# A change to a kernel

A Trainium2 kernel in raw Bass. Each change is traced through the code before it is run; then its result is given, and at the end why.

## The inputs

The reference program's inputs, by name, type and shape:

~~~text
x: float32 [4, 512, 512]
fside_BxSxS_0: float32 [4, 512, 512]
cond_512: float32 [4, 128]
L0_cond_w: float32 [512]
L0_cond_u: float32 [512]
L0_attn_Wq: float32 [512, 512]
L0_attn_Wk: float32 [512, 512]
L0_attn_Wv: float32 [512, 512]
L0_attn_Wg: float32 [512, 512]
L0_attn_Wo: float32 [512, 512]
L0_attn_gamma: float32 [512]
L0_attn_beta: float32 [512]
L0_cond2_w: float32 [512]
L0_cond2_u: float32 [512]
L0_ffn_gate_weight: float32 [16, 512]
L0_ffn_e_score_correction_bias: float32 [16]
L0_ffn_gate_proj: float32 [16, 352, 512]
L0_ffn_up_proj: float32 [16, 352, 512]
L0_ffn_down_proj: float32 [16, 512, 352]
L0_ffn_shared_gate_w: float32 [704, 512]
L0_ffn_shared_up_w: float32 [704, 512]
L0_ffn_shared_down_w: float32 [512, 704]
L1_cond_w: float32 [512]
L1_cond_u: float32 [512]
L1_attn_W_in: float32 [2192, 512]
L1_attn_W_theta: float32 [32, 512]
L1_attn_W_lambda: float32 [16, 512]
L1_attn_W_out: float32 [512, 1024]
L1_attn_B_bias: float32 [1, 64]
L1_attn_C_bias: float32 [1, 64]
L1_attn_A_log: float32 [16]
L1_attn_D_param: float32 [16]
L1_attn_dt_bias: float32 [16]
L1_cond2_w: float32 [512]
L1_cond2_u: float32 [512]
L1_ffn_gate_w: float32 [2048, 512]
L1_ffn_up_w: float32 [2048, 512]
L1_ffn_down_w: float32 [512, 2048]
~~~

## The kernel

This version passes the check below. Parts that the changes do not touch are left out, as marked.

~~~python
from contextlib import ExitStack
import concourse.bass as bass
from concourse import mybir
import numpy as np
F32 = mybir.dt.float32
F32R = mybir.dt.float32r
BF16 = mybir.dt.bfloat16
U32 = mybir.dt.uint32
ALU = mybir.AluOpType
ACT = mybir.ActivationFunctionType
AX = mybir.AxisListType
P = 128
NB, T, D = 4, 512, 512
NC = D // P
NT = T // P
LAYERS = 4
GH, GK = 16, 32
HPC = P // GK
NE, EI, NSH = 16, 352, 2
ST = -(-NSH * EI // P)
MT = ST + NE * EI // P
GUW, DW = 2 * NC * P, D
WSLOTS = 4
SH, SP_, SN = 16, 64, 64
DI = SH * SP_
FI = 2048
FB = FI // 512
QB = 32
MAGIC = 12582912.0
TWO_PI = (6.28125, float(np.float32(2 * np.pi - 6.28125)),
          2 * np.pi - 6.28125 - float(np.float32(2 * np.pi - 6.28125)))
class Event:
    def __init__(self, sem, per, unit=1, before=0):
        self.sem, self.per, self.unit, self.before = sem, per, unit, before
    def at(self, b, k):
        return (b * self.per + k + self.before) * self.unit
def constant_table():
# ... lines 38 to 62 left out
    parts["low16"] = np.tile(np.tril(np.ones((NE, NE)), -1).reshape(1, -1), (P, 1))
    parts["low4"] = np.tile(np.tril(np.ones((4, 4)), -1).reshape(1, -1), (P, 1))
    parts["eps"] = np.tile(np.array([[1e-5, 1.1920929e-07, 1.0, 0.0]]), (P, 1))
    at, n = {}, 0
    for k, v in parts.items():
        at[k] = (n, v.shape[1])
        n += v.shape[1]
    return at, np.concatenate(list(parts.values()), 1).astype(np.float32)
def value_selectors():
    selv = np.zeros((P, GK, HPC, GK), np.float32)
    for h in range(HPC):
        for v in range(GK):
            selv[h * GK + v, v, h, :] = 1.0
    return selv.reshape(P, -1)
def expert_rows():
    sel = np.zeros((3, NE, NE * EI), np.float32)
    for e in range(NE):
        sel[:, e, e * EI:(e + 1) * EI] = 1.0
    return sel.reshape(3 * NE, -1)
def build(nc, A, out, scratch_fq, scratch_mx):
    cat, ctab = constant_table()
    ctx = ExitStack()
    with ctx:
        def sb(name, cols, parts=P):
            return ctx.enter_context(nc.sbuf_tensor("sb_" + name, [parts, cols], F32))
        def ev(name, per, unit=1, before=0):
            return Event(ctx.enter_context(nc.semaphore(name)), per, unit, before)
        banks = [ctx.enter_context(nc.psum_tensor(f"bank{i}", [P, 512], F32)) for i in range(8)]
        def bank(i, rows=P):
            return banks[i][0:rows, :]
        passed = ctx.enter_context(nc.semaphore("passed"))
        def hold(eng):
            eng.sem_inc(passed, 1)
        const = sb("const", ctab.shape[1])
        def cst(name, rows=P):
            a, n = cat[name]
            return const[0:rows, a:a + n]
        eps_ln, eps_rms, one = (const[:, cat["eps"][0] + i:cat["eps"][0] + i + 1] for i in range(3))
        xT = sb("xT", NC * T)
        hT = sb("hT", NC * T)
        R = [sb(f"ratio{i}", NC * T) for i in range(LAYERS)]
        small = sb("small", 1024)
        pos = [0]
        def carve(n, parts=P):
            pos[0] += n
            return small[0:parts, pos[0] - n:pos[0]]
        wu = carve(LAYERS * 2 * NC)
        wu4 = wu.rearrange("p (l a c) -> p l a c", l=LAYERS, a=2)
        condT = carve(NB)
        tf = carve(NB)
        dscale = carve(NB)
        oscale = carve(NB + 1)
        dec0 = carve(LAYERS * NC)
        decay = carve((NB + 1) * LAYERS * NC)
        decay_b = carve(2 * LAYERS * NC)
        osc_b = carve(2)
        comb = carve(NT * NE)
# ... lines 120 to 132 left out
        WCOLS = 17408
        work = sb("work", WCOLS)
        def w(a, n, parts=P):
            assert a + n <= WCOLS, (a, n)
            return work[0:parts, a:a + n]
        RCOLS = 12288
        parts = ctx.enter_context(nc.sbuf_tensor("sb_parts", [P, RCOLS], F32R))
        selv_r = ctx.enter_context(nc.sbuf_tensor("sb_selv_r", [P, GK * P], F32R))
# ... lines 141 to 144 left out
        x_copied = ev("x_copied", 1)
        stored = ev("stored", 1, 16, 1)
        setup_pe = ev("setup_pe", 0)
        setup_act = ev("setup_act", 0)
        setup_dve = ev("setup_dve", 0)
        ld_f = [ev(f"ld_f{i}", 4, 16, 2) for i in range(2)]
        r_min = ev("r_min", 8, 1, 4)
        r_exp = ev("r_exp", 8, 1, 4)
        r_min2 = ev("r_min2", 8, 1, 4)
        r_exp2 = ev("r_exp2", 8, 1, 4)
        r_done = ev("r_done", 8, 1, 4)
        sig_ready = ev("sig_ready", LAYERS * NC)
        h_ready = ev("h_ready", LAYERS)
        x_ready = ev("x_ready", LAYERS * NC)
        prep_ld = [ev(f"prep_ld{i}", 0, 16) for i in range(4)]
        prep_v = ev("prep_v", 0)
        prep_q = ev("prep_q", 0)
        prep_t = ev("prep_t", 0)
        prep_c = ev("prep_c", 0)
        prep_st = [ev(f"prep_st{i}", 0, 16) for i in range(2)]
        ld_gw = ev("ld_gw", NC, 16)
        g_proj = ev("g_proj", NC)
        g_evac = ev("g_evac", NC)
        g_vlo = ev("g_vlo", NC)
        NS = NC * GK
# ... lines 170 to 173 left out
        NG = GK // 4
# ... lines 175 to 205 left out
        ld_sw = ev("ld_sw", 4, 16)
        ld_so = ev("ld_so", 2, 16)
        s_proj = ev("s_proj", 1)
        s_sq = ev("s_sq", 1)
# ... lines 210 to 240 left out
        s_st = ev("s_st", NT - 1)
        s_state = ev("s_state", NT - 1)
        s_gx = ev("s_gx", NT)
        s_dx = ev("s_dx", NT)
        s_xdec = ev("s_xdec", NT - 1)
        s_sdec = ev("s_sdec", NT - 1)
        s_y = ev("s_y", NT)
        s_yss = ev("s_yss", NT)
        s_yr = ev("s_yr", NT)
        s_yn = ev("s_yn", NT)
        s_tr = ev("s_tr", NT)
        s_ynT = ev("s_ynT", NT)
        s_out = ev("s_out", 1)
        ld_fw = [ev(f"ld_fw{s}", 2, 16) for s in range(2)]
        f_tx = ev("f_tx", NT)
        f_qx = ev("f_qx", NT)
        f_tq = ev("f_tq", NT)
        f_xT = ev("f_xT", NT)
        f_gate = ev("f_gate", NT * FB)
        f_mul = ev("f_mul", NT * FB)
        f_gu = ev("f_gu", NT * FB)
        f_silu = ev("f_silu", NT * FB)
        f_q = ev("f_q", NT * FB)
        f_tr = ev("f_tr", NT * FB)
        f_hT = ev("f_hT", NT * FB)
# ... lines 266 to 268 left out
        NSB, NPB = 3, 6
# ... lines 270 to 286 left out
        def split_slots(at, n):
            return [[parts[:, at + (2 * s + i) * n:at + (2 * s + i + 1) * n] for i in range(2)] for s in range(2)]
        guw = split_slots(0, GUW)
        dnw = split_slots(4096, DW)
# ... lines 291 to 294 left out
        fch = [w(13824 + s * T, T) for s in range(2)]
        def ch(ap, c):
            return ap[:, c * T:(c + 1) * T]
        block = ctx.enter_context(nc.Block())
        NIN, NQV = 4, 3
# ... lines 300 to 305 left out
        NFQ, NMX = 26, 48
        NPREP = NFQ + NMX
        wzx = big[:, 0:8192].rearrange("p (m c o) -> p m c o", m=4, c=NC)
        wout = big[:, 8192:12288].rearrange("p (m c o) -> p m c o", m=2, c=4)
        wm6 = w(14912, 1024).rearrange("p (c o) -> p c o", c=NC)
        ynT = w(0, 8 * T)
        ynT8 = ynT.rearrange("p (i t) -> p i t", i=8)
        xh = [w(4096 + k * 1024, 1024) for k in range(NT)]
        o = 8192
        Xd = w(o, 1024)
        Md = w(o + 1024, 1024).rearrange("p (s n) -> p s n", s=2)
        Xg = [w(o + 2048, 1024), w(14272, 1024)]
        Yt = [w(o + 3072, 1024), w(15296, 1024)]
        state = w(o + 4096, 1024, SN)
        tm = w(13312, NT * 3 * SH).rearrange("p (k a h) -> p k a h", k=NT, a=3)
        Btm = w(13504, NT * SN).rearrange("p (k n) -> p k n", k=NT)
        Gm = w(13760, NT * P).rearrange("p (k n) -> p k n", k=NT)
        Dx = w(16320, 1024)
# ... lines 324 to 350 left out
        def r3(ap, n):
            return ap.rearrange("p (a n) -> p a n", n=n)
        def store_prepared(sp, i):
            s = i % 2
            sp.wait_ge(prep_c.sem, i + 1)
            src = r3(pt_[s], P)
            if i < NFQ:
                dst = scratch_fq[i // 4][:, :, (i % 4) * P:(i % 4 + 1) * P]
            else:
                k = i - NFQ
                dst = scratch_mx[k // 12][(k // 4) % 3][:, :, (k % 4) * P:(k % 4 + 1) * P]
            sp.dma_start(dst, src).then_inc(prep_st[s].sem, 16)
        def load_f(sp, n, f_row):
            sp.dma_start(fch[n % 2], f_row[n % NC]).then_inc(ld_f[n % 2].sem, 16)
        f_next = A["fT"][1:NB + 1]
        x_next = A["xT"][1:NB + 1]
        @block.sync
        def _(sp):
            sp.sem_inc(stored.sem, 16)
            for dst, src in ((const[:, :], A["consts"]), (condT, A["condT"]),
                             (wu, A["wu"]), (gb, A["gb"]), (gwT, A["gwT"]),
                             (gate_bias, A["gate_bias"].rearrange("(a n) -> a n", a=1).to_broadcast([P, NE])),
                             (bcb, A["bc_bias"]), (alog, A["A_log"].rearrange("(a n) -> a n", n=1)),
                             (dtb, A["dt_bias"].rearrange("(a n) -> a n", n=1)),
                             (Dbc, A["D_param"].rearrange("(a n) -> a n", a=1).to_broadcast([P, SH]))):
                sp.dma_start(dst, src).then_inc(ld_const.sem, 16)
            load_f(sp, 4, A["fT"][0])
            load_f(sp, 5, A["fT"][0])
            for i in range(NPREP):
                s = i % NIN
                if i >= NIN:
                    sp.wait_ge(prep_q.sem, i - NIN + 1)
                sp.dma_start(pin[s], A["w_fq"][i] if i < NFQ else A["w_mx"][i - NFQ]).then_inc(prep_ld[s].sem, 16)
                if i >= 3:
                    store_prepared(sp, i - 3)
# ... lines 386 to 395 left out
            sp.dma_start(gw, A["w_qkvg"][0]).then_inc(ld_gw.sem, 16)
            sp.dma_start(r3(xnext, T), A["xT"][0]).then_inc(ld_x.sem, 16)
            with sp.Fori(0, NB) as b:
                sp.wait_ge(h_ready.sem, h_ready.at(b, 1))
                sp.dma_start(wo, A["wo"]).then_inc(ld_wo.sem, 16)
                for c in range(1, NC):
# ... lines 402 to 404 left out
                for j in range(MT):
# ... lines 406 to 419 left out
                    if j % 6 == 5 and 2 <= n < 8:
                        sp.wait_ge(r_done.sem, r_done.at(b, n - 1))
                        load_f(sp, n, A["fT"][b] if n < NC else f_next[b])
                sp.wait_ge(m_down.sem, m_down.at(b, MT))
                for m in (2, 3, 0, 1):
                    sp.dma_start(wzx[:, m, :, :], scratch_fq[m]).then_inc(ld_sw.sem, 16)
                for m in range(2):
                    sp.dma_start(wout[:, m, :, :], scratch_fq[4 + m]).then_inc(ld_so.sem, 16)
                for ib in range(FB):
                    s = ib % 2
                    if ib == 0:
                        sp.wait_ge(s_xz.sem, s_xz.at(b, NT * 4))
                    elif ib == 1:
                        sp.wait_ge(s_out.sem, s_out.at(b, 1))
                    else:
                        sp.wait_ge(f_down.sem, f_down.at(b, ib - 1))
                    sp.dma_start(fw[s], scratch_mx[ib].rearrange("m p c o -> p m c o")).then_inc(ld_fw[s].sem, 16)
                sp.dma_start(r3(xnext, T), x_next[b]).then_inc(ld_x.sem, 16)
                sp.wait_ge(f_gu.sem, f_gu.at(b, NT * FB))
                sp.dma_start(gw, A["w_qkvg"][0]).then_inc(ld_gw.sem, 16)
                sp.wait_ge(x_ready.sem, x_ready.at(b, LAYERS * NC))
                sp.dma_start(out[b], r3(xT[:, :], T)).then_inc(stored.sem, 16)
            sp.wait_ge(stored.sem, 16 * (NB + 1))
            sp.wait_ge(ld_x.sem, 16 * (NB + 1))
            sp.wait_ge(ld_gw.sem, 16 * (NB * NC + 1))
        @block.tensor
        def _(pe):
# ... lines 447 to 456 left out
            with pe.Fori(0, NB) as b:
                def project(m, k):
                    return pe.matmul(bank(m), gw[:, m, k, :], ch(hT, k), start=(k == 0), stop=(k == NC - 1))
                def chunk(c):
                    u = b * NC + c
# ... lines 462 to 486 left out
                def reduce_group(c, g):
                    u = b * NC + c
                    pe.wait_ge(g_prod.sem, u * GK + 4 * g + 5)
                    if g == 0:
                        pe.wait_ge(y_evac.sem, u + 1)
                        hold(pe)
                    red = cst("red")[:, (7 - g) * HPC:(15 - g) * HPC]
                    for j in range(4):
                        mm = pe.matmul(bank(4)[32 * j:32 * j + 32, :], red, Pb[(c * GK + 4 * g + j) % NPB],
                                       start=(g == 0), stop=(g == NG - 1))
                    mm.then_inc(g_red.sem, 1)
                pe.wait_ge(h_ready.sem, h_ready.at(b, 1))
                hold(pe)
                pe.wait_ge(ld_gw.sem, ld_gw.at(b, 1))
# ... lines 501 to 507 left out
                for k in range(NC):
                    mm = pe.matmul(bank(0), cst("avg_d"), ch(yT, k), start=(k == 0), stop=(k == NC - 1))
                mm.then_inc(ln_mean.sem, 1)
                pe.wait_ge(ln_sq.sem, ln_sq.at(b, 1))
# ... lines 512 to 520 left out
                mm.then_inc(o_done.sem, 1)
                pe.wait_ge(h_ready.sem, h_ready.at(b, 2))
                for t in range(NT):
                    for k in range(NC):
# ... lines 525 to 528 left out
                def three(dst, lhs, rhs, first, last):
                    pe.matmul(dst, lhs[0], rhs[0], start=first, stop=False)
                    pe.matmul(dst, lhs[0], rhs[1], start=False, stop=False)
                    return pe.matmul(dst, lhs[1], rhs[0], start=False, stop=last)
                def project_in(j, which, dst):
                    for k in range(NC):
                        a = (which * NC + k) * P
                        mm = three(dst, [x[:, a:a + P] for x in guw[j % 2]], [ch(x, k) for x in hsp],
                                   k == 0, k == NC - 1)
                    return mm
                def down(j):
                    pe.wait_ge(m_dlo.sem, m_dlo.at(b, j + 1))
                    pe.wait_ge(m_inter.sem, m_inter.at(b, j + 1))
                    for oc in range(NC):
                        mm = three(bank(oc), [x[:, oc * P:(oc + 1) * P] for x in dnw[j % 2]], isp[j % 2],
                                   j == 0, j == MT - 1)
                    mm.then_inc(m_down.sem, 1)
# ... lines 546 to 566 left out
                down(MT - 1)
                pe.wait_ge(h_ready.sem, h_ready.at(b, 3))
                pe.wait_ge(ld_sm.sem, ld_sm.at(b, 1))
                for i, (a, n) in enumerate(((0, 64), (64, 64), (128, 128))):
                    for k in range(NC):
                        mm = pe.matmul(bank(i, n), wm6[:, k, a:a + n], ch(hT, k), start=(k == 0), stop=(k == NC - 1))
                mm.then_inc(s_proj.sem, 1)
                pe.wait_ge(ld_sw.sem, ld_sw.at(b, 4))
                idn = cst("ident")
                for i in range(NT * 4):
# ... lines 577 to 608 left out
                    for kk in range(NC):
                        mm = pe.matmul(bank(6 + i % 2), ch(hT, kk)[:, k * P:(k + 1) * P], wzx[:, m, kk, :],
                                       start=(kk == 0), stop=(kk == NC - 1))
                    mm.then_inc(s_xz.sem, 1)
                pe.wait_ge(s_silu.sem, s_silu.at(b, NT * 4))
                pe.wait_ge(s_gm.sem, s_gm.at(b, 1))
                def cs_bcast(k, g):
                    for hh in range(4):
                        h = g * 4 + hh
                        mm = pe.matmul(bank(5 + g % 2)[:, hh * P:(hh + 1) * P], cst("selh", SH)[:, h * P:(h + 1) * P],
                                       cst_[:, k * P:(k + 1) * P], start=True, stop=True)
                    mm.then_inc(s_csb.sem, 1)
                def diagonal(k, g):
                    pe.wait_ge(s_m.sem, s_m.at(b, k * 4 + g + 1))
                    for hh in range(4):
                        h = g * 4 + hh
                        mm = pe.matmul(bank(h // 8)[:, (h % 8) * SP_:(h % 8 + 1) * SP_],
                                       Md[:, g % 2, hh * P:(hh + 1) * P],
                                       Xg[k % 2][:, h * SP_:(h + 1) * SP_], start=True, stop=True)
                    mm.then_inc((s_yd if g == 3 else s_mu).sem, 1)
                def y_transposes(k):
                    pe.wait_ge(s_yn.sem, s_yn.at(b, k + 1))
                    for i in range(8):
                        mm = pe.transpose(bank(2 + i // 4)[:, (i % 4) * P:(i % 4 + 1) * P],
                                          Yt[k % 2][:, i * P:(i + 1) * P], idn)
                    mm.then_inc(s_tr.sem, 1)
                for k in range(NT):
                    t = slice(k * P, (k + 1) * P)
                    if k:
                        pe.wait_ge(s_y.sem, s_y.at(b, k))
                    for h in range(2):
                        col = slice(h * 512, (h + 1) * 512)
                        mm = pe.matmul(bank(h), cst("shift"), xh[k][:, col], start=True, stop=(k == 0))
                        if k:
                            mm = pe.matmul(bank(h), cst("edge"), xh[k - 1][:, col], start=False, stop=True)
                    mm.then_inc(s_shift.sem, 1)
                    cs_bcast(k, 0)
                    cs_bcast(k, 1)
                    pe.wait_ge(s_diff.sem, s_diff.at(b, k * 4 + 1))
                    cs_bcast(k, 2)
                    pe.wait_ge(s_xg.sem, s_xg.at(b, k + 1))
                    diagonal(k, 0)
                    pe.wait_ge(s_diff.sem, s_diff.at(b, k * 4 + 2))
                    cs_bcast(k, 3)
                    diagonal(k, 1)
                    if k:
                        y_transposes(k - 1)
                    if k:
                        pe.wait_ge(s_ynT.sem, s_ynT.at(b, k))
                        pe.wait_ge(s_state.sem, s_state.at(b, k))
                    else:
                        pe.wait_ge(s_tmc.sem, s_tmc.at(b, 1))
                    for h in range(2):
                        mm = pe.matmul(bank(2 + h), BCn[:, 1, t], state[:, h * 512:(h + 1) * 512],
                                       start=True, stop=True)
                    mm.then_inc(s_yo.sem, 1)
                    diagonal(k, 2)
                    diagonal(k, 3)
                    if k < NT - 1:
                        pe.wait_ge(s_xdec.sem, s_xdec.at(b, k + 1))
                        for h in range(2):
                            mm = pe.matmul(bank(4 + 3 * h, SN), Btm[:, k, :], Xd[:, h * 512:(h + 1) * 512],
                                           start=True, stop=True)
                        mm.then_inc(s_st.sem, 1)
                pe.wait_ge(s_y.sem, s_y.at(b, NT))
                y_transposes(NT - 1)
                pe.wait_ge(ld_so.sem, ld_so.at(b, 2))
                pe.wait_ge(s_ynT.sem, s_ynT.at(b, NT))
                for oc in range(NC):
                    for i in range(8):
                        mm = pe.matmul(bank(oc), wout[:, i // 4, i % 4, oc * P:(oc + 1) * P], ch(ynT, i),
                                       start=(i == 0), stop=(i == 7))
                mm.then_inc(s_out.sem, 1)
                pe.wait_ge(h_ready.sem, h_ready.at(b, 4))
                def x_transpose(t):
                    if t:
                        pe.wait_ge(f_qx.sem, f_qx.at(b, t))
                    for c in range(NC):
                        mm = pe.transpose(bank(7)[:, c * P:(c + 1) * P], ch(hT, c)[:, t * P:(t + 1) * P], idn)
                    mm.then_inc(f_tx.sem, 1)
                def xq_transpose(t):
                    pe.wait_ge(f_qx.sem, f_qx.at(b, t + 1))
                    if t == 1:
                        pe.wait_ge(f_xT.sem, f_xT.at(b, 1))
                    elif t > 1:
                        pe.wait_ge(f_hT.sem, f_hT.at(b, t - 1))
                    for c in range(NC):
                        mm = pe.transpose(bank(6)[:, c * P:(c + 1) * P], fqx[t % 2][:, c * P:(c + 1) * P], idn)
                    mm.then_inc(f_tq.sem, 1)
                x_transpose(0)
                xq_transpose(0)
                x_transpose(1)
                def f_transposes(i):
                    pe.wait_ge(f_q.sem, f_q.at(b, i + 1))
                    if i < NT - 1:
                        pe.wait_ge(f_xT.sem, f_xT.at(b, i + 2))
                    else:
                        pe.wait_ge(f_hT.sem, f_hT.at(b, i))
                    for c in range(4):
                        mm = pe.transpose(bank(6)[:, c * P:(c + 1) * P], fq[i % 2][:, c * P:(c + 1) * P], idn)
                    mm.then_inc(f_tr.sem, 1)
                def f_downs(ib):
                    pe.wait_ge(f_hT.sem, f_hT.at(b, (ib + 1) * NT))
                    for oc in range(NC):
                        for i in range(4):
                            mm = pe.matmul(bank(oc), fw[ib % 2][:, 2, i, oc * P:(oc + 1) * P], hqT[ib % 2][:, i, :],
                                           start=(ib == 0 and i == 0), stop=(ib == FB - 1 and i == 3))
                    mm.then_inc(f_down.sem, 1)
# ... lines 717 to 744 left out
        def ratio_exps(act, b, n, second):
            if second:
                act.wait_ge(r_min2.sem, r_min2.at(b, n + 1))
                act.activation(eup[:, T:2 * T], fmin_u, ACT.Exp).then_inc(r_exp2.sem, 1)
            else:
                act.wait_ge(r_min.sem, r_min.at(b, n + 1))
                act.activation(ekp[:, T:2 * T], fmin_e, ACT.Exp)
                act.activation(eup[:, T:2 * T], fmin_u, ACT.Exp).then_inc(r_exp.sem, 1)
        @block.scalar
        def _(act):
            act.sem_inc(y_evac.sem, 1)
            act.wait_ge(setup_pe.sem, 1)
            act.activation(tf, bank(0)[:, 0:NB], ACT.Sigmoid)
            act.wait_ge(ld_const.sem, 16 * 10)
            act.activation(dec0.rearrange("p (l c) -> p l c", l=LAYERS), wu4[:, :, 0, :], ACT.Exp)
            act.activation(negA, alog, ACT.Exp)
            act.drain()
# ... lines 762 to 777 left out
            with act.Fori(0, NB) as b:
                def sigmoids(i, src):
                    for c in range(NC):
                        if i:
                            act.wait_ge(x_ready.sem, x_ready.at(b, (i - 1) * NC + c + 1))
                        act.activation(ch(hT, c), ch(src, c), ACT.Sigmoid).then_inc(sig_ready.sem, 1)
                act.wait_ge(ld_x.sem, ld_x.at(b, 0))
                sigmoids(0, xnext)
                act.wait_ge(stored.sem, stored.at(b, 0))
                act.activation(xT[:, :], xnext, ACT.Copy).then_inc(x_copied.sem, 1)
                def evacuate(c):
                    s = c % 2
                    act.wait_ge(g_proj.sem, g_proj.at(b, c + 1))
                    if c >= 2:
                        act.wait_ge(g_prod.sem, g_prod.at(b, (c - 1) * GK))
                    act.activation(vhi[s], bank(2), ACT.Copy)
                    act.activation(ag[s], bank(3), ACT.Sigmoid)
                    act.activation(kg[s], bank(1), ACT.Copy)
                    act.activation(qg[s], bank(0), ACT.Copy, scale=float(GK) ** -0.5).then_inc(g_evac.sem, 1)
                evacuate(0)
                for c in range(NC):
                    if c + 1 < NC:
                        evacuate(c + 1)
                    act.wait_ge(g_red.sem, g_red.at(b, (c + 1) * NG))
                    act.activation(ch(yT, c), bank(4), ACT.Copy).then_inc(y_evac.sem, 1)
                act.wait_ge(ln_cent.sem, ln_cent.at(b, 1))
                act.activation(ysq, yT, ACT.Square).then_inc(ln_sq.sem, 1)
# ... lines 805 to 807 left out
                def gu_hi(j):
                    act.wait_ge(ld_mw[j % WSLOTS].sem, ld_mw[j % WSLOTS].at(b, j // WSLOTS + 1))
                    if j >= 2:
                        act.wait_ge(m_up.sem, m_up.at(b, j - 1))
                    i = j - ST
                    if i >= 0:
                        act.wait_ge(ld_ms[i % WSLOTS].sem, ld_ms[i % WSLOTS].at(b, i // WSLOTS + 1))
                        act.activation(mselb[i % 2], msel[i % WSLOTS], ACT.Copy)
                    act.activation(guw[j % 2][0], mraw[j % WSLOTS][:, 0:GUW], ACT.Copy).then_inc(m_guhi.sem, 1)
                gu_hi(0)
                act.wait_ge(h_ready.sem, h_ready.at(b, 2))
                act.activation(hsp[0], hT[:, :], ACT.Copy).then_inc(m_hhi.sem, 1)
                act.wait_ge(m_logit.sem, m_logit.at(b, 1))
                act.activation(comb, bank(7)[:, 0:NT * NE], ACT.Sigmoid).then_inc(m_score.sem, 1)
                for j in range(MT):
                    act.wait_ge(m_gate.sem, m_gate.at(b, j + 1))
# ... lines 824 to 840 left out
                    act.activation(isp[j % 2][0], inter, ACT.Copy).then_inc(m_ihi.sem, 1)
                sigmoids(2, xT)
                act.wait_ge(s_proj.sem, s_proj.at(b, 1))
                act.activation(vt, bank(2)[64:64 + SH, :], ACT.Copy).then_inc(s_raw.sem, 1)
# ... lines 845 to 847 left out
                act.activation(th, bank(2, SN), ACT.Copy)
                act.activation(lamt, bank(2)[96:96 + SH, :], ACT.Sigmoid).then_inc(s_th.sem, 1)
                act.wait_ge(s_v.sem, s_v.at(b, 1))
                act.activation(nab, nab, ACT.Exp)
                act.drain()
                act.activation(nab, nab, ACT.Ln, bias=one[0:SH, :]).then_inc(s_ln.sem, 1)
                for i in range(NT * 4):
# ... lines 855 to 871 left out
                    if i % 4 < 2:
                        q = act.activation(xh[k][:, h * 512:(h + 1) * 512], bank(6 + h), ACT.Silu)
                    else:
                        q = act.activation(ynT8[:, 4 * h:4 * h + 4, k * P:(k + 1) * P], r3(bank(6 + h), P), ACT.Silu)
                    q.then_inc(s_silu.sem, 1)
                def decay_exp(k, g):
                    act.wait_ge(s_diff.sem, s_diff.at(b, k * 4 + g + 1))
                    act.activation(Md[:, g % 2, :], Md[:, g % 2, :], ACT.Exp).then_inc(s_exp.sem, 1)
                def normalise(k):
                    act.wait_ge(s_yr.sem, s_yr.at(b, k + 1))
                    act.activation(Yt[k % 2], Yt[k % 2], ACT.Copy, scale=ss[:, 2:3]).then_inc(s_yn.sem, 1)
                def y_evacuate(k):
                    act.wait_ge(s_tr.sem, s_tr.at(b, k + 1))
                    for i in range(2):
                        q = act.activation(ynT8[:, 4 * i:4 * i + 4, k * P:(k + 1) * P], r3(bank(2 + i), P), ACT.Copy)
                    q.then_inc(s_ynT.sem, 1)
                for k in range(NT):
                    decay_exp(k, 0)
                    if k:
                        normalise(k - 1)
                    decay_exp(k, 1)
                    decay_exp(k, 2)
                    if k:
                        y_evacuate(k - 1)
                    decay_exp(k, 3)
                    act.wait_ge(s_y.sem, s_y.at(b, k + 1))
                    act.activation(Dx, Yt[k % 2], ACT.Square, accum_out=ss[:, 0:1])
                    act.drain()
                    act.activation(ss[:, 1:2], ss[:, 0:1], ACT.Sqrt, bias=eps_rms, scale=1.0 / DI).then_inc(s_yss.sem, 1)
                normalise(NT - 1)
                y_evacuate(NT - 1)
                sigmoids(3, xT)
                for i in range(FB * NT + 1):
                    if i < NT:
                        act.wait_ge(f_tq.sem, f_tq.at(b, i + 1))
                        act.activation(xqT[:, :, i * P:(i + 1) * P], r3(bank(6), P), ACT.Copy).then_inc(f_xT.sem, 1)
                    if i < FB * NT:
                        act.wait_ge(f_gate.sem, f_gate.at(b, i + 1))
                        if i >= 2:
                            act.wait_ge(f_mul.sem, f_mul.at(b, i - 1))
                        act.activation(fs[i % 2], bank(4), ACT.Silu).then_inc(f_silu.sem, 1)
                    if i:
                        ib, t = (i - 1) // NT, (i - 1) % NT
                        act.wait_ge(f_tr.sem, f_tr.at(b, i))
# ... lines 916 to 920 left out
        def _(pool):
            pool.sem_inc(g_prod.sem, 1)
            for i in range(NPREP):
                s, v, src = i % 2, pv[i % NQV], pin[i % NIN]
                pool.wait_ge(prep_v.sem, i + 1)
                if i >= NFQ:
                    pool.tensor_tensor(v, v, pm[i % NQV], ALU.add)
                    pool.drain()
                    pool.tensor_tensor(v, v, pm[i % NQV], ALU.subtract)
                else:
                    f3 = pamx[i % NQV][:, 4:8].unsqueeze(2).to_broadcast([P, 4, P])
                    pool.tensor_tensor(r3(v, P), r3(v, P), f3, ALU.mult)
# ... lines 933 to 937 left out
                if i >= NFQ:
                    sc = pamx[i % NQV][:, 16:32].unsqueeze(2).to_broadcast([P, 16, QB])
                    pool.tensor_tensor(r3(pq[s], QB), r3(v, QB), sc, ALU.mult).then_inc(prep_q.sem, 1)
                else:
                    pool.tensor_tensor(pq[s], v, src, ALU.add).then_inc(prep_q.sem, 1)
            with pool.Fori(0, NB) as b:
# ... lines 944 to 948 left out
                def low(dst, src, hi):
                    return pool.tensor_tensor(dst, src, hi.bitcast(F32), ALU.subtract)
                def gu_lo(j):
                    pool.wait_ge(m_guhi.sem, m_guhi.at(b, j + 1))
                    low(guw[j % 2][1], mraw[j % WSLOTS][:, 0:GUW], guw[j % 2][0]).then_inc(m_gulo.sem, 1)
                gu_lo(0)
                pool.wait_ge(m_hhi.sem, m_hhi.at(b, 1))
                low(hsp[1], hT[:, :], hsp[0]).then_inc(m_hlo.sem, 1)
                for j in range(MT):
                    if j + 1 < MT:
# ... lines 959 to 961 left out
                def per_head(dst, src, factor):
                    rows = dst.shape[0]
                    f3 = factor.unsqueeze(2).to_broadcast([rows, SH, SP_])
                    return pool.tensor_tensor(r3(dst, SP_), r3(src, SP_), f3, ALU.mult)
                pool.wait_ge(s_tmc.sem, s_tmc.at(b, 1))
                pool.wait_ge(s_silu.sem, s_silu.at(b, NT * 4))
                per_head(Xg[0], xh[0], tm[:, 0, 0, :]).then_inc(s_gx.sem, 1)
                for k in range(NT):
# ... lines 970 to 973 left out
                    if k < NT - 1:
                        pool.wait_ge(s_xg.sem, s_xg.at(b, k + 1))
                        per_head(Xd, Xg[k % 2], dend[:, hs]).then_inc(s_xdec.sem, 1)
                        per_head(Xg[(k + 1) % 2], xh[k + 1], tm[:, k + 1, 0, :]).then_inc(s_gx.sem, 1)
                        pool.wait_ge(s_yo.sem, s_yo.at(b, k + 1))
                        per_head(state, state, eL[0:SN, hs]).then_inc(s_sdec.sem, 1)
        @block.vector
        def _(dve):
            tt, ts, stt = dve.tensor_tensor, dve.tensor_scalar, dve.scalar_tensor_tensor
            def bcast(ap, n):
                return ap.unsqueeze(2).to_broadcast([ap.shape[0], ap.shape[1], n])
# ... lines 985 to 997 left out
            def quantise(dst, src, v, m, amx):
                nbk = 512 // QB
                quantise_head(src, v, m, amx)
                dve.drain()
                tt(v, v, m, ALU.add)
                dve.drain()
                tt(v, v, m, ALU.subtract)
                dve.drain()
                return tt(r3(dst, QB), r3(v, QB), bcast(amx[:, nbk:2 * nbk], QB), ALU.mult)
# ... lines 1007 to 1018 left out
            LC = LAYERS * NC
# ... lines 1020 to 1022 left out
            def ratio_start(b, n):
                g0, c = (2, n) if 0 <= n < NC else (0, n % NC)
                f = fch[n % 2]
                dve.wait_ge(ld_f[n % 2].sem, ld_f[n % 2].at(b, n // 2 + 1))
                ts(fmin_e, f, 30.0, None, ALU.min)
                ts(fmin_u, f, wu4[:, g0, 1, c:c + 1], 30.0, ALU.add, ALU.min).then_inc(r_min.sem, 1)
# ... lines 1029 to 1094 left out
            with dve.Fori(0, NB) as b:
                def gate(i):
                    for c in range(NC):
                        dve.wait_ge(sig_ready.sem, sig_ready.at(b, i * NC + c + 1))
                        q = tt(ch(hT, c), ch(hT, c), ch(R[i], c), ALU.mult)
                    q.then_inc(h_ready.sem, 1)
                def residual(i):
                    for oc in range(NC):
                        tt(ch(xT, oc), ch(xT, oc), bank(oc), ALU.add).then_inc(x_ready.sem, 1)
                    dve.drain()
                gate(0)
                def v_low(c):
                    dve.wait_ge(g_evac.sem, g_evac.at(b, c + 1))
                    tt(vlo[c % 2], bank(2), vhi[c % 2].bitcast(F32), ALU.subtract).then_inc(g_vlo.sem, 1)
# ... lines 1109 to 1212 left out
                dve.wait_ge(m_down.sem, m_down.at(b, MT))
                residual(1)
                gate(2)
                dve.wait_ge(s_raw.sem, s_raw.at(b, 1))
                ts(vt, vt, dtb, None, ALU.add)
# ... lines 1218 to 1275 left out
                dve.wait_ge(s_tm.sem, s_tm.at(b, 1))
                dve.tensor_copy(tm[:, :, :, :], bank(2)[:, 0:NT * 3 * SH].rearrange("p (k a h) -> p k a h", k=NT, a=3))
                dve.tensor_copy(Btm[:, :, :], bank(3)[:, 0:NT * SN].rearrange("p (k n) -> p k n", k=NT))
                dve.tensor_copy(csl, bank(4)[:, 0:NT * SH])
                dve.memset(state[:, :], 0.0)
                dve.drain()
                tt(r3(dend, SH), r3(csl, SH), tm[:, :, 2, :], ALU.subtract).then_inc(s_tmc.sem, 1)
                dve.drain()
                dve.wait_ge(s_cb.sem, s_cb.at(b, 1))
                tt(Gm[:, :, :], r3(bank(5), P), cst("tri").unsqueeze(1).to_broadcast([P, NT, P]), ALU.mult)\
                    .then_inc(s_gm.sem, 1)
                dve.wait_ge(s_exps.sem, s_exps.at(b, 1))
                for k in range(NT):
                    def differences(g):
                        dve.wait_ge(s_csb.sem, s_csb.at(b, k * 4 + g + 1))
                        if g >= 2:
                            dve.wait_ge(s_mu.sem, s_mu.at(b, k * 3 + g - 1))
                        tt(r3(Md[:, g % 2, :], P), r3(bank(5 + g % 2), P),
                           bcast(tm[:, k, 2, g * 4:(g + 1) * 4], P), ALU.subtract).then_inc(s_diff.sem, 1)
                    def masked(g):
                        dve.wait_ge(s_exp.sem, s_exp.at(b, k * 4 + g + 1))
                        m3 = r3(Md[:, g % 2, :], P)
                        stt(out=m3, in0=m3, scalar=10000.0, in1=Gm[:, k, :].unsqueeze(1).to_broadcast([P, 4, P]),
                            op0=ALU.min, op1=ALU.mult).then_inc(s_m.sem, 1)
                        dve.drain()
# ... lines 1301 to 1306 left out
                    for h in range(2):
                        tt(r3(Xd[:, h * 512:(h + 1) * 512], SP_), r3(bank(h), SP_),
                           bcast(tm[:, k, 1, h * 8:(h + 1) * 8], SP_), ALU.mult)
                    dve.drain()
                    dve.wait_ge(s_gx.sem, s_gx.at(b, k + 1))
                    tt(x, x, Xd, ALU.add).then_inc(s_xg.sem, 1)
                    differences(1)
                    masked(0)
                    differences(2)
                    masked(1)
                    differences(3)
                    masked(2)
                    masked(3)
                    y = Yt[k % 2]
                    dve.wait_ge(s_yo.sem, s_yo.at(b, k + 1))
                    for h in range(2):
                        tt(r3(y[:, h * 512:(h + 1) * 512], SP_), r3(bank(2 + h), SP_),
                           bcast(ecs[:, k * SH + h * 8:k * SH + h * 8 + 8], SP_), ALU.mult)
                    dve.drain()
                    dve.wait_ge(s_dx.sem, s_dx.at(b, k + 1))
                    tt(y, y, Dx, ALU.add)
                    dve.drain()
                    dve.wait_ge(s_yd.sem, s_yd.at(b, k + 1))
                    for h in range(2):
                        yh = y[:, h * 512:(h + 1) * 512]
                        tt(yh, yh, bank(h), ALU.add)
                    dve.drain()
                    tt(r3(y, P), r3(y, P), ynT8[:, :, k * P:(k + 1) * P], ALU.mult).then_inc(s_y.sem, 1)
                    if k < NT - 1:
                        dve.wait_ge(s_sdec.sem, s_sdec.at(b, k + 1))
                        dve.wait_ge(s_st.sem, s_st.at(b, k + 1))
                        for h in range(2):
                            st = state[:, h * 512:(h + 1) * 512]
                            q = tt(st, st, bank(4 + 3 * h, SN), ALU.add)
                        q.then_inc(s_state.sem, 1)
                dve.wait_ge(s_yss.sem, s_yss.at(b, NT))
                dve.reciprocal(ss[:, 2:3], ss[:, 1:2]).then_inc(s_yr.sem, 1)
                dve.wait_ge(s_out.sem, s_out.at(b, 1))
                residual(2)
                gate(3)
                def quantise_x(t):
                    dve.wait_ge(f_tx.sem, f_tx.at(b, t + 1))
                    if t >= 2:
                        dve.wait_ge(f_tq.sem, f_tq.at(b, t - 1))
                    quantise(fqx[t % 2], bank(7), fv, fm, famx).then_inc(f_qx.sem, 1)
                    dve.drain()
                quantise_x(0)
                quantise_x(1)
                for i in range(FB * NT):
                    dve.wait_ge(f_silu.sem, f_silu.at(b, i + 1))
                    dve.wait_ge(f_gu.sem, f_gu.at(b, i + 1))
                    tt(fh, fs[i % 2], bank(5), ALU.mult).then_inc(f_mul.sem, 1)
# ... lines 1359 to 1365 left out
                dve.wait_ge(f_down.sem, f_down.at(b, FB))
                residual(3)
def host_arrays(i):
    ct = np.ascontiguousarray
    def channel_major(x):
        return ct(x.transpose(0, 2, 1).reshape(NB, NC, P, T).transpose(0, 2, 1, 3))
    def per_channel(v):
        return v.reshape(NC, P).T
    def k_major(wt):
        o, k = wt.shape
        return wt.T.reshape(k // P, P, o).transpose(1, 0, 2)
    r = {}
    r["consts"] = constant_table()[1]
    r["moe_sel"] = expert_rows()
    rows = np.arange(NB + 1) % NB
    r["xT"] = ct(channel_major(i["x"])[rows])
    r["fT"] = ct(channel_major(i["fside_BxSxS_0"])[rows].transpose(0, 2, 1, 3))
    r["selv"] = value_selectors()
# ... lines 1384 to 1386 left out
    def by_value(v):
        return v.reshape(NC, HPC, GK // 4, 4, *v.shape[1:]).swapaxes(1, 3).reshape(v.shape)
    r["gb"] = ct(np.concatenate([per_channel(by_value(i["L0_attn_gamma"])),
                                 per_channel(by_value(i["L0_attn_beta"]))], 1))
# ... lines 1391 to 1397 left out
    pad = np.zeros((ST * P - NSH * EI, D), np.float32)
    gate = np.concatenate([i["L0_ffn_shared_gate_w"], pad, i["L0_ffn_gate_proj"].reshape(NE * EI, D)])
    up = np.concatenate([i["L0_ffn_shared_up_w"], pad, i["L0_ffn_up_proj"].reshape(NE * EI, D)])
    down = np.concatenate([i["L0_ffn_shared_down_w"].T, pad,
                           i["L0_ffn_down_proj"].transpose(0, 2, 1).reshape(NE * EI, D)])
    gu = np.stack([k_major(gate), k_major(up)], 1).reshape(P, 2, NC, MT, P)
    r["moe_w"] = ct(np.concatenate([gu.transpose(3, 0, 1, 2, 4).reshape(MT, P, GUW), down.reshape(MT, P, D)], 2))
    win, th, lam, wout = (i[f"L1_attn_{n}"] for n in ("W_in", "W_theta", "W_lambda", "W_out"))
    dtw = win[2 * DI + 2 * SN:]
    r["w_fq"] = ct(np.concatenate([win[:2 * DI], wout.reshape(D, 2, 512).transpose(1, 0, 2).reshape(2 * D, 512),
                                   win[2 * DI:2 * DI + 2 * SN], th, th, dtw, lam, lam, dtw]).reshape(-1, P, 512))
    g, u, d = i["L1_ffn_gate_w"], i["L1_ffn_up_w"], i["L1_ffn_down_w"]
    mx = np.stack([g.reshape(FB, 512, D), u.reshape(FB, 512, D), d.reshape(D, FB, 512).transpose(1, 0, 2)], 1)
    r["w_mx"] = ct(mx.reshape(-1, P, 512))
    return r
def kernel(**inputs):
    import concourse.bacc as _bacc
    from concourse.bass_utils import run_bass_kernel_spmd as _run
    nc = _bacc.Bacc("TRN2", target_bir_lowering=False, num_devices=1)
    arrays = host_arrays({k: np.asarray(v) for k, v in inputs.items()})
    A = {k: nc.dram_tensor(k, list(v.shape), F32, kind="ExternalInput").ap() for k, v in arrays.items()}
    out = nc.dram_tensor("out", [NB, P, NC, T], F32, kind="ExternalOutput").ap()
    fq = nc.dram_tensor("scratch_fq", [7, P, 4, 512], F32, kind="Internal").ap()
    mx = nc.dram_tensor("scratch_mx", [FB, 3, P, 4, 512], F32, kind="Internal").ap()
    build(nc, A, out, fq, mx)
    got = _run(nc, [arrays], core_ids=[0]).results[0]["out"]
    return np.ascontiguousarray(got.transpose(0, 2, 1, 3).reshape(NB, D, T).transpose(0, 2, 1))
~~~

## The check

Each version is built for the chip and then run in the instruction-level simulator with its race detector on. The run must end, and the outputs must be finite and agree with the reference within bounds. A version can fail by a data race, a semaphore race, a deadlock, NaN or inf, wrong values, a read of memory that it has not written, or a refusal by the build. The simulator fills memory that was never written with NaN and refuses most reads of bytes that still belong to an earlier tile.

## Change 1, to the kernel above

~~~diff
--- before.py
+++ after.py
@@ -154,7 +154,7 @@
         r_exp2 = ev("r_exp2", 8, 1, 4)
         r_done = ev("r_done", 8, 1, 4)
         sig_ready = ev("sig_ready", LAYERS * NC)
-        h_ready = ev("h_ready", LAYERS)
+        h_ready = ev("h_ready", LAYERS - 1)
         x_ready = ev("x_ready", LAYERS * NC)
         prep_ld = [ev(f"prep_ld{i}", 0, 16) for i in range(4)]
         prep_v = ev("prep_v", 0)
@@ -250,7 +250,8 @@
         s_yn = ev("s_yn", NT)
         s_tr = ev("s_tr", NT)
         s_ynT = ev("s_ynT", NT)
-        s_out = ev("s_out", 1)
+        s_out = ev("s_out", NT)
+        h_tile = ev("h_tile", NT)
         ld_fw = [ev(f"ld_fw{s}", 2, 16) for s in range(2)]
         f_tx = ev("f_tx", NT)
         f_qx = ev("f_qx", NT)
@@ -362,6 +363,8 @@
             sp.dma_start(dst, src).then_inc(prep_st[s].sem, 16)
         def load_f(sp, n, f_row):
             sp.dma_start(fch[n % 2], f_row[n % NC]).then_inc(ld_f[n % 2].sem, 16)
+        def tile_of(x, k):
+            return x[:, :].rearrange("p (c t) -> p c t", c=NC)[:, :, k * P:(k + 1) * P]
         f_next = A["fT"][1:NB + 1]
         x_next = A["xT"][1:NB + 1]
         @block.sync
@@ -430,7 +433,7 @@
                     if ib == 0:
                         sp.wait_ge(s_xz.sem, s_xz.at(b, NT * 4))
                     elif ib == 1:
-                        sp.wait_ge(s_out.sem, s_out.at(b, 1))
+                        sp.wait_ge(s_out.sem, s_out.at(b, NT))
                     else:
                         sp.wait_ge(f_down.sem, f_down.at(b, ib - 1))
                     sp.dma_start(fw[s], scratch_mx[ib].rearrange("m p c o -> p m c o")).then_inc(ld_fw[s].sem, 16)
@@ -632,6 +635,16 @@
                         mm = pe.transpose(bank(2 + i // 4)[:, (i % 4) * P:(i % 4 + 1) * P],
                                           Yt[k % 2][:, i * P:(i + 1) * P], idn)
                     mm.then_inc(s_tr.sem, 1)
+                def out_project(k):
+                    if k == 0:
+                        pe.wait_ge(ld_so.sem, ld_so.at(b, 2))
+                    else:
+                        pe.wait_ge(x_ready.sem, x_ready.at(b, 2 * NC + k))
+                    for oc in range(NC):
+                        for i in range(8):
+                            mm = pe.matmul(bank(7)[:, oc * P:(oc + 1) * P], wout[:, i // 4, i % 4, oc * P:(oc + 1) * P],
+                                           ynT8[:, i, k * P:(k + 1) * P], start=(i == 0), stop=(i == 7))
+                    mm.then_inc(s_out.sem, 1)
                 for k in range(NT):
                     t = slice(k * P, (k + 1) * P)
                     if k:
@@ -642,6 +655,8 @@
                         if k:
                             mm = pe.matmul(bank(h), cst("edge"), xh[k - 1][:, col], start=False, stop=True)
                     mm.then_inc(s_shift.sem, 1)
+                    if k:
+                        pe.wait_ge(s_state.sem, s_state.at(b, k))
                     cs_bcast(k, 0)
                     cs_bcast(k, 1)
                     pe.wait_ge(s_diff.sem, s_diff.at(b, k * 4 + 1))
@@ -653,34 +668,30 @@
                     diagonal(k, 1)
                     if k:
                         y_transposes(k - 1)
+                    diagonal(k, 2)
                     if k:
                         pe.wait_ge(s_ynT.sem, s_ynT.at(b, k))
-                        pe.wait_ge(s_state.sem, s_state.at(b, k))
                     else:
                         pe.wait_ge(s_tmc.sem, s_tmc.at(b, 1))
                     for h in range(2):
                         mm = pe.matmul(bank(2 + h), BCn[:, 1, t], state[:, h * 512:(h + 1) * 512],
                                        start=True, stop=True)
                     mm.then_inc(s_yo.sem, 1)
-                    diagonal(k, 2)
                     diagonal(k, 3)
                     if k < NT - 1:
                         pe.wait_ge(s_xdec.sem, s_xdec.at(b, k + 1))
                         for h in range(2):
-                            mm = pe.matmul(bank(4 + 3 * h, SN), Btm[:, k, :], Xd[:, h * 512:(h + 1) * 512],
+                            mm = pe.matmul(bank(4 + h, SN), Btm[:, k, :], Xd[:, h * 512:(h + 1) * 512],
                                            start=True, stop=True)
                         mm.then_inc(s_st.sem, 1)
+                    if k:
+                        out_project(k - 1)
                 pe.wait_ge(s_y.sem, s_y.at(b, NT))
                 y_transposes(NT - 1)
-                pe.wait_ge(ld_so.sem, ld_so.at(b, 2))
                 pe.wait_ge(s_ynT.sem, s_ynT.at(b, NT))
-                for oc in range(NC):
-                    for i in range(8):
-                        mm = pe.matmul(bank(oc), wout[:, i // 4, i % 4, oc * P:(oc + 1) * P], ch(ynT, i),
-                                       start=(i == 0), stop=(i == 7))
-                mm.then_inc(s_out.sem, 1)
-                pe.wait_ge(h_ready.sem, h_ready.at(b, 4))
+                out_project(NT - 1)
                 def x_transpose(t):
+                    pe.wait_ge(h_tile.sem, h_tile.at(b, t + 1))
                     if t:
                         pe.wait_ge(f_qx.sem, f_qx.at(b, t))
                     for c in range(NC):
@@ -891,16 +902,18 @@
                         normalise(k - 1)
                     decay_exp(k, 1)
                     decay_exp(k, 2)
+                    decay_exp(k, 3)
                     if k:
                         y_evacuate(k - 1)
-                    decay_exp(k, 3)
                     act.wait_ge(s_y.sem, s_y.at(b, k + 1))
                     act.activation(Dx, Yt[k % 2], ACT.Square, accum_out=ss[:, 0:1])
                     act.drain()
                     act.activation(ss[:, 1:2], ss[:, 0:1], ACT.Sqrt, bias=eps_rms, scale=1.0 / DI).then_inc(s_yss.sem, 1)
                 normalise(NT - 1)
                 y_evacuate(NT - 1)
-                sigmoids(3, xT)
+                for k in range(NT):
+                    act.wait_ge(x_ready.sem, x_ready.at(b, 2 * NC + k + 1))
+                    act.activation(tile_of(hT, k), tile_of(xT, k), ACT.Sigmoid).then_inc(sig_ready.sem, 1)
                 for i in range(FB * NT + 1):
                     if i < NT:
                         act.wait_ge(f_tq.sem, f_tq.at(b, i + 1))
@@ -1285,6 +1298,9 @@
                 tt(Gm[:, :, :], r3(bank(5), P), cst("tri").unsqueeze(1).to_broadcast([P, NT, P]), ALU.mult)\
                     .then_inc(s_gm.sem, 1)
                 dve.wait_ge(s_exps.sem, s_exps.at(b, 1))
+                def residual_tile(k):
+                    dve.wait_ge(s_out.sem, s_out.at(b, k + 1))
+                    tt(tile_of(xT, k), tile_of(xT, k), r3(bank(7), P), ALU.add).then_inc(x_ready.sem, 1)
                 for k in range(NT):
                     def differences(g):
                         dve.wait_ge(s_csb.sem, s_csb.at(b, k * 4 + g + 1))
@@ -1317,6 +1333,8 @@
                     differences(3)
                     masked(2)
                     masked(3)
+                    if k >= 2:
+                        residual_tile(k - 2)
                     y = Yt[k % 2]
                     dve.wait_ge(s_yo.sem, s_yo.at(b, k + 1))
                     for h in range(2):
@@ -1337,13 +1355,17 @@
                         dve.wait_ge(s_st.sem, s_st.at(b, k + 1))
                         for h in range(2):
                             st = state[:, h * 512:(h + 1) * 512]
-                            q = tt(st, st, bank(4 + 3 * h, SN), ALU.add)
+                            q = tt(st, st, bank(4 + h, SN), ALU.add)
                         q.then_inc(s_state.sem, 1)
                 dve.wait_ge(s_yss.sem, s_yss.at(b, NT))
                 dve.reciprocal(ss[:, 2:3], ss[:, 1:2]).then_inc(s_yr.sem, 1)
-                dve.wait_ge(s_out.sem, s_out.at(b, 1))
-                residual(2)
-                gate(3)
+                residual_tile(NT - 2)
+                for k in range(NT):
+                    if k == NT - 1:
+                        residual_tile(k)
+                    dve.wait_ge(sig_ready.sem, sig_ready.at(b, 3 * NC + k + 1))
+                    tt(tile_of(hT, k), tile_of(hT, k), tile_of(R[3], k), ALU.mult).then_inc(h_tile.sem, 1)
+                dve.drain()
                 def quantise_x(t):
                     dve.wait_ge(f_tx.sem, f_tx.at(b, t + 1))
                     if t >= 2:
~~~

### Trace

1. The hunks in order.
- `h_ready` goes from `LAYERS` to `LAYERS - 1` increments per trip.
- `s_out` goes from 1 to `NT`, and a new `h_tile` has `NT`.
- `tile_of(x, k)` views columns k*128 to k*128+127 of all four chunks.
- SP: the load of `fw[1]` waits for `s_out.at(b, NT)`.
- PE: a new `out_project(k)` writes `bank(7)` from `wout` and tile k of `ynT8`.
- PE loop: the `s_state` wait moves before `cs_bcast(k, 0)`, `diagonal(k, 2)` moves before the `s_ynT` wait, the state product moves from banks 4/7 to 4/5, and `out_project(k - 1)` comes at the end of a trip.
- PE tail: the four-bank output product goes, `out_project(NT - 1)` comes, and `x_transpose` waits on `h_tile` in place of `h_ready.at(b, 4)`.
- ACT: `decay_exp(k, 3)` comes before `y_evacuate(k - 1)`, and `sigmoids(3, xT)` becomes four token tiles.
- DVE: `residual_tile` adds `bank(7)` to `xT`, the state add reads banks 4/5, and `residual(2)`/`gate(3)` become tile work.

2. Are the counts right? `h_ready` had four gates, and now only `gate(0)`, `gate(2)` and one hidden call for layer 1 can increment it; the waits printed are `.at(b, 1)`, `2` and `3`. `x_ready` still gets 4 increments for layer 2, because NT = NC = 4. `residual_tile(k)` gives number 2*4+k+1, so trip 0 reaches 9, 10, 11, 12 and `residual(3)` ends at 16. `sig_ready` gets 4 per layer, and the DVE waits of `3 * NC + k + 1` are 13 to 16. `s_out` gets one each from `out_project(0..3)`. All of them close.

3. Can the state product on bank 5 hit `cs_bcast`? Group 2 is written to bank 5+0 = 5 and read by `differences(2)`. On PE `diagonal(k, 2)` waits for `s_m` 4k+3, which `masked(2)` gives after `differences(3)`, hence after `differences(2)`; bank 5 is free when the state product starts. `cs_bcast(k+1, 0)` then writes bank 5, but only behind `s_state.at(b, k)` of that next trip, given by the DVE add that reads bank 5. `q.then_inc` is on h = 1, the bank 5 read itself, and bank 4 is read by the op before it on an in-order engine. Closed.

4. Does the earlier `s_state` wait deadlock? For trip 1 PE waits for `s_state` 1. DVE needs `s_sdec` 1 and `s_st` 1. Pool gives `s_sdec` after `s_yo` 1, and PE gave both `s_yo` 1 and `s_st` 1 in trip 0. No cycle.

5. Does the moved `diagonal(k, 2)` deadlock? It needs `masked(2)`, which needs ACT's `decay_exp(k, 2)`, and DVE reaches it past `differences(3)`, which needs `s_csb` 4k+4 and `s_mu` 3k+2 (`diagonal(k, 1)`). PE issued both before. ACT now does `decay_exp(k, 3)` first, needing `s_diff` 4k+4, also given. Then `y_evacuate(k-1)` needs `s_tr` from `y_transposes(k - 1)`, placed before `diagonal(k, 2)`. No cycle. `diagonal(k, 2)` writes bank 1 (h = 8..11), whose shift data DVE read before giving `s_xg`. Closed.

6. Are operands of `out_project(k)` ready? `ynT8` tile k is complete at `s_ynT` k+1. Trip k+1 waits for `s_ynT.at(b, k+1)` before its end. `wout` is behind `ld_so` 2 in `out_project(0)`. The later z halves of `ynT8` used by DVE lie in other tiles. Output columns oc*P are channel block oc with tokens on the free axis, so `tile_of(xT, k)` against `r3(bank(7), P)` matches as [P, 4, 128]. Each group starts and finishes before the next, so clearing bits in the shared bank harms none.

7. Is bank 7 safe between successive projections?
- `out_project(1)` (end of PE trip 2) waits for `x_ready` 9, from `residual_tile(0)` in DVE trip 2, placed before the `s_yo` wait; that one needs `s_out` 1 from PE trip 1.
- `out_project(2)` waits for 10, from `residual_tile(1)` in DVE trip 3, needing `s_out` 2 of PE trip 2.
- `out_project(3)` waits for 11, from `residual_tile(2)` after the DVE loop, needing `s_out` 3.
Each wait has its giver earlier. The first write to bank 7 follows `s_silu.at(b, NT * 4)`, so the z/x evacuations are past. Closed.

8. ACT tail: tile k reads `xT` tile k after `x_ready` 8+k+1 and writes `hT` tile k. PE's reads of `hT` for `wzx` ended before `s_silu` 16. Closed. `fw[1]` on SP now follows the fourth `out_project`, so `wout` is no longer in use. Closed.

9. What protects bank 7 after `out_project(3)`? The PE order is `out_project(NT - 1)`, then `x_transpose(0)`, which does
`pe.wait_ge(h_tile.sem, h_tile.at(b, t + 1))` with t = 0, so it needs only `h_tile` 1, and then `pe.transpose(bank(7)[:, c * P:(c + 1) * P], ...)` for c = 0..3. The `if t:` wait does not apply.
Who gives `h_tile` 1? The DVE loop at k = 0: wait for `sig_ready` 13, multiply tile 0, increment. `residual_tile(3)` is called only at k = 3, after `h_tile` 1, 2 and 3. It waits for `s_out` 4 and reads all of `bank(7)`.

10. Could another wait hold the transpose back? `residual_tile(3)` can start only after the last matmul of `out_project(3)`; the transpose stands right behind that matmul and needs `h_tile` 1. Removing `h_ready.at(b, 4)` removed the wait that had implied every residual was done. `x_ready` 12 is waited on only by ACT's fourth tile, not by PE. `xq_transpose(0)` and its `f_qx` wait come after `x_transpose(0)`. Nothing orders the DVE read of bank 7 before the PE write.

11. How do they meet? `h_tile` 1 depends on ACT's first tile sigmoid, after `y_evacuate(3)`, which PE also passes before `out_project(3)`. That projection is 32 matmuls, ample time for a 512-element sigmoid and multiply to finish. So the transposes run at about the moment `s_out` 4 releases DVE: PE writes bank 7 while VectorE reads it. Even if ACT were slow, the pair would be unordered. The Trainium skill (PSUM page) says that a TensorE write and a VectorE read on one bank and quadrant at once raise a collision and give the reader wrong data, and that no hardware arbitration helps. Overwriting would also put transposed `hT` in the residual of tile 3.

12. The rest: `quantise_x(0)` reads bank 7 after `f_tx` 1 on the same engine as `residual_tile(3)` and later. `x_transpose(1)` waits for `f_qx` 1, which DVE gives after `residual_tile(3)`, so only t = 0 is exposed. No cycle arises from `h_tile` 2.

13. Weighed: the counts, the move to bank 5 and the successive projections close. The open pair is `x_transpose(0)` writing bank 7 against `residual_tile(3)` reading it, present on every trip of b, starting with the first. Wrong values would follow from the same pair, but the race detector sees the unordered accesses first. The forecast is a data race on bank 7.

Verdict before the run: it fails with a data race (chance of passing: 3 in 100).

### Result

The version failed with a data race.

~~~text
PsumBankConflict: PSUM bank conflict (core 0): DVE READ(bank7) and the earlier PE WRITE(bank7) both use PSUM bank 7, partitions 0-31, and nothing orders them: the earlier instruction is PE instruction #3055 and engine DVE is only synchronized with PE instructions through #3051.
Prior Instruction I-4878 :  PE Matmult out=[dt.float32@bank7_set+384:[[512, 128], [1, 128]]] in=[dt.float32@sb_const_set:[[3344, 128], [1, 128]], dt.float32@sb_hT_set+1536:[[2048, 128], [1, 128]]] start_tensor_calc=True stop_tensor_calc=True is_transpose=True tile_size=(128, 128) tile_position=(0, 0)  update:S[f_tx]++1
Current Instruction I-11874 : DVE TensorTensor wait:S[s_out]>=R[DVE_tmp_10253] out=[dt.float32@sb_xT_set+384:[[2048, 128], [512, 4], [1, 128]]] in=[dt.float32@sb_xT_set+384:[[2048, 128], [512, 4], [1, 128]], dt.float32@bank7_set:[[512, 128], [1, 512]]] op=AluOpType.add  update:S[x_ready]++1
~~~

## Trying a fix

Step 9 already found this. PE #3055 (I-4878) is the c = 3 write of `x_transpose(0)` at bank7+384; I-11874 is the read in `residual_tile(3)`. DVE is synchronized only through #3051, the last matmul of `out_project(3)` behind `s_out` 4. PE needs a wait for `x_ready` 12.

~~~diff
--- before.py
+++ after.py
@@ -691,4 +691,5 @@
                 pe.wait_ge(s_ynT.sem, s_ynT.at(b, NT))
                 out_project(NT - 1)
+                pe.wait_ge(x_ready.sem, x_ready.at(b, 3 * NC))
                 def x_transpose(t):
                     pe.wait_ge(h_tile.sem, h_tile.at(b, t + 1))
~~~

`x_ready` 12 comes from the add that reads bank 7, so every later transpose is ordered behind it. That add needs `s_out` 4, issued before the new wait, and `sig_ready` 13 to 15, which rest on `x_ready` 9 to 11; no cycle follows. Counts stay as they are, and increment 13 follows `f_down`. The remaining risk is a second fault in the moved work or in left-out lines, which is judged small. Chance of passing: 90 in 100.

The patched version passed the check.

The pass bears out the forecast in the simulator; the patched version was not run on a chip. The wait cures the fault: `x_ready` 12 is the increment of the add that reads bank 7. It gives up the overlap of `x_transpose(0)` with that add and with the multiplies of tiles 1 and 2 that DVE issues before it; the multiply of tile 0 had to be done in any case, since it gives `h_tile` 1. The tile-wise projections and residuals stay. No other printed place needs the same mend.

## Why change 1 failed

A PSUM bank may be overwritten only after its last read, and an increment does not order the work that its engine issues after it. `h_tile` 1 says that tile 0 of `hT` is ready; the last read of `bank(7)` comes later in the DVE queue. `s_out` orders that read behind the projection and does nothing for the write that follows.

Before the change, the output product went to banks 0 to 3, so no residual of this layer read bank 7; in the printed code the last DVE read of it was the state add of k = 2, which PE waited for with `s_state` 3. `pe.wait_ge(h_ready.sem, h_ready.at(b, 4))` also stood behind every residual add, because `gate(3)` gave that count after `residual(2)`. The change moved the residual's reads to bank 7 and removed that wait.

A chip would be harmed too: the Trainium skill's PSUM page says that a TensorE write and a VectorE read of one bank and quadrant at once raise an error and mostly give the reader wrong data, with no arbitration. A late read would take transposed `hT`.

The trace in hindsight. The forecast was right. Steps 9 and 10 decided it and hold. Step 12's claim that `x_transpose(1)` is covered by `f_qx` 1 holds too, since DVE gives it after `residual_tile(3)`. Step 11's "ample time" is an estimate, and the finding does not need it. Step 2 rested on a left-out `h_ready` increment for layer 1. The pass of the patched version settles, for the simulator, the doubts about bank 5 and the deadlock cycles in steps 3 to 7.

To carry over. When a whole-result wait is split into per-tile waits, check the first write that reuses a bank or buffer against the last read of its old contents, and not only against the tile whose data that write needs.
